# A change to a kernel

A Trainium2 kernel in raw Bass for eight cores. Each change is traced through the code before it is run; then its result is given, and at the end why.

## The inputs

From the reference program:

~~~python
kernel_name = 'mk_adj_ffn_d1_adj_r2_69e2d6'
~~~

The reference program's inputs, by name, type and shape, before any split over the cores:

~~~text
x: float32 [8, 1024, 256]
adj: int32 [8, 1024, 1024]
L0_gnn_attn_w: float32 [3, 512]
L0_gnn_attn_b: float32 [3]
L0_gnn_W1: float32 [3, 256, 1024]
L0_gnn_b1: float32 [3, 1024]
L0_gnn_W2: float32 [3, 1024, 256]
L0_gnn_b2: float32 [3, 256]
L0_gnn_g1: float32 [3, 256]
L0_gnn_beta1: float32 [3, 256]
L0_gnn_g2: float32 [3, 256]
L0_gnn_beta2: float32 [3, 256]
L0_ffn_ln_g: float32 [256]
L0_ffn_ln_b: float32 [256]
L0_ffn_attn_w: float32 [256, 256]
L0_ffn_attn_b: float32 [256]
L0_ffn_gate_w: float32 [8, 256]
L0_ffn_fc1_w: float32 [8, 1024, 256]
L0_ffn_fc1_b: float32 [8, 1024]
L0_ffn_fc2_w: float32 [8, 256, 1024]
L0_ffn_fc2_b: float32 [8, 256]
L0_ffn_next_w: float32 [256, 256]
L0_ffn_next_b: float32 [256]
~~~

## The kernel

This version passes the check below. Parts that the changes do not touch are left out, as marked.

~~~python
from contextlib import ExitStack
import concourse.bass as bass
from concourse import mybir
P = 128
F32 = mybir.dt.float32
BF16 = mybir.dt.bfloat16
F16 = mybir.dt.float16
I32 = mybir.dt.int32
ALU = mybir.AluOpType
ACT = mybir.ActivationFunctionType
CORES = 8
EPS = 1e-5
SLOPE = 0.2
NOT_NBR = 2.0 ** 100
LEAST = -(2.0 ** 120)
W_SCALE, IN_SCALE = 2.0 ** 8, 2.0 ** 4
def adj_ffn_kernel(nc, x, adj, attn_rows, attn_b, w1, w2, bias1, b2_rows, rows, norm_cols, ffn_cols, out_cols,
                   attn_w, next_w, eye, out):
    N, D = x.shape
    NT = N // P
    L = attn_rows.shape[0]
    KD = D // P
    STAGES = w1.shape[0]
    HID = w1.shape[2]
    KH = HID // P
    UR = 4
    U = UR * P
    HALVES = NT // UR
    GNN = L * HALVES
    W_SLOTS = 3
    HID_BANKS = 4
    W_CHUNK, W_BUFS = 1024, 4
    W1_CHUNKS = KD * HID // W_CHUNK
    CHUNKS = 2 * W1_CHUNKS
    assert HALVES == 2 and STAGES == L + HALVES and N == NT * P
    with ExitStack() as ctx:
        def sb(name, shape, dt=F32):
            return ctx.enter_context(nc.sbuf_tensor(name, shape, dt))
        def sem(name):
            return ctx.enter_context(nc.semaphore(name))
        X = sb("X", [P, NT, D + 1])
# ... lines 42 to 50 left out
        row_s = sb("row_s", [P, L, 4, D])
# ... lines 52 to 75 left out
        G = sb("G", [P, NT])
        H = sb("H", [P, NT])
# ... lines 78 to 83 left out
        NORMS = 4
# ... lines 85 to 110 left out
        agg = [ctx.enter_context(nc.psum_tensor(f"agg{i}", [P, 512], F32)) for i in range(UR)]
        ff = [ctx.enter_context(nc.psum_tensor(f"ff{i}", [P, 512], F32)) for i in range(2)]
        work = [ctx.enter_context(nc.psum_tensor(f"work{i}", [P, 512], F32)) for i in range(2)]
# ... lines 114 to 119 left out
        def hid_bank(u, k):
            if u < GNN:
                return ((work[0], work[1], agg[2], agg[3]), (work[0], agg[0], agg[1], work[1]))[u % HALVES][k % HID_BANKS]
            return ((work[0], work[1], agg[2], agg[3]), (work[0], work[1], agg[0], agg[1]))[u - GNN][k % HID_BANKS]
        def nbr_bank(it):
            return (agg[0], agg[1], agg[3], agg[0])[it] if it < UR else work[0]
        x_loaded = [sem(f"x_loaded{i}") for i in range(HALVES)]
        adj_loaded = [sem(f"adj_loaded{i}") for i in range(NT)]
# ... lines 128 to 147 left out
        var_ready = [sem(f"var_ready{i}") for i in range(NORMS + 1)]
        rstd_ready = [sem(f"rstd_ready{i}") for i in range(NORMS + 1)]
        shift_ready = [sem(f"shift_ready{i}") for i in range(NORMS + 1)]
        START = NORMS
        xn_ready = [sem(f"xn_ready{i}") for i in range(HALVES)]
        s_ready = sem("s_ready")
        s_done = sem("s_done")
        s_again = sem("s_again")
        k_dots_done = sem("k_dots_done")
        rows_scaled = sem("rows_scaled")
        dots_done = sem("dots_done")
        cols_ready = sem("cols_ready")
        guard_ready = sem("guard_ready")
        near_guard = sem("near_guard")
        near_h_bcast = sem("near_h_bcast")
        near_bcast = sem("near_bcast")
        near_h_copied = sem("near_h_copied")
        near_agg_done = sem("near_agg_done")
        drop_ready = sem("drop_ready")
        factor_ready = sem("factor_ready")
        near_moved = sem("near_moved")
        h_bcast = sem("h_bcast")
        bcast_done = sem("bcast_done")
        h_copied = sem("h_copied")
        t_ready = sem("t_ready")
        masked = sem("masked")
        dve_masked = sem("dve_masked")
        probs_ready = sem("probs_ready")
        agg_done = sem("agg_done")
        agg_moved = sem("agg_moved")
        h_ready = sem("h_ready")
        turn_done = sem("turn_done")
        hT_scaled = sem("hT_scaled")
        hT_high = sem("hT_high")
        hT_low = sem("hT_low")
        eb_ready = sem("eb_ready")
        w_high = sem("w_high")
        w_split = sem("w_split")
        hid_done = sem("hid_done")
        gelu_done = sem("gelu_done")
        hid_high = sem("hid_high")
        hid_low = sem("hid_low")
        sums_done = sem("sums_done")
        ff_moved = sem("ff_moved")
        z_ready = sem("z_ready")
        x_ready = sem("x_ready")
        betas_doubled = sem("betas_doubled")
        residual_ready = sem("residual_ready")
        n1_ready = sem("n1_ready")
        front_ready = sem("front_ready")
        front_done = sem("front_done")
        front_moved = sem("front_moved")
        attn_done = sem("attn_done")
        xa_split = sem("xa_split")
        yT_ready = sem("yT_ready")
        next_done = sem("next_done")
        o_gelu = sem("o_gelu")
        out_ready = sem("out_ready")
        table_loaded = sem("table_loaded")
        dve_step = sem("dve_step")
        pool_step = sem("pool_step")
        assert L == 3
        block = ctx.enter_context(nc.Block())
        def splits(l):
            return ((0, CHUNKS + W1_CHUNKS), (CHUNKS + W1_CHUNKS, 3 * CHUNKS), (3 * CHUNKS, 4 * CHUNKS),
                    (4 * CHUNKS, STAGES * CHUNKS))[l]
        DVE_MASKS = [((0,) if l == 0 else (), (3, 6) if l == 0 else (3,))[half] for l in range(L) for half in range(HALVES)]
        def masks_before(u, t, by_dve):
            by = lambda v, n: sum((i in DVE_MASKS[v]) == by_dve for i in range(n))
            return sum(by(v, NT) for v in range(u)) + by(u, t + 1)
        OUT_COLS = (((0, U),), ((0, U // 2), (U // 2, U)))
        y_bank = (ff, work)
        next_bank = ((agg[2], agg[3]), (agg[0], agg[1]))
        def half_rows(tensor, half):
            return tensor[half * U:(half + 1) * U, :].rearrange("(p q) d -> p q d", q=UR)
        def tile_cols(row, t):
            half, q = divmod(t, UR)
            return row[:, half * U:(half + 1) * U].rearrange("p (x q) -> p q x", q=UR)[:, q]
        @block.sync
        def _(sp):
            def load_chunk(c):
                s, i = divmod(c, CHUNKS)
                if c >= W_BUFS:
                    sp.wait_ge(w_split, c - W_BUFS + 1)
                if i < W1_CHUNKS:
                    k = W_CHUNK // HID
                    src = w1[s].rearrange("(k p) n -> p k n", p=P)[:, i * k:(i + 1) * k]
                else:
                    k = W_CHUNK // D
                    src = w2[s].rearrange("(k p) n -> p k n", p=P)[:, (i - W1_CHUNKS) * k:(i - W1_CHUNKS + 1) * k]
                sp.dma_start(chunk[:, c % W_BUFS].rearrange("p (k n) -> p k n", k=k), src).then_inc(chunk_in[c % W_BUFS], 16)
            sp.dma_start(x_raw[:, 0:UR], half_rows(x, 0)).then_inc(x_loaded[0], 16)
            sp.dma_start(x_raw[:, UR:NT], half_rows(x, 1)).then_inc(x_loaded[1], 16)
            for t in range(NT):
                half, q = divmod(t, UR)
                sp.dma_start(adj_in[:, (t + UR) % NT], half_rows(adj, half)[:, q]).then_inc(adj_loaded[t], 16)
            for dst, src in ((b2_rows_in, b2_rows.partition_broadcast(P)), (row_s[:], rows.partition_broadcast(P))):
                sp.dma_start(dst, src).then_inc(rows_in, 16)
            sp.dma_start(attn_row[:, 1:L], attn_rows[1:L].partition_broadcast(P)).then_inc(later_rows_in, 16)
# ... lines 247 to 252 left out
            for c in range(CHUNKS, (STAGES - 1) * CHUNKS):
                load_chunk(c)
            sp.wait_ge(guard_ready, GNN)
            for half in range(HALVES):
                sp.dma_start(x_in[:, half * UR:(half + 1) * UR], half_rows(x, half)).then_inc(xin_loaded, 16)
            for c in range((STAGES - 1) * CHUNKS, STAGES * CHUNKS):
                load_chunk(c)
            for f in range(HALVES):
                for i, (a, b) in enumerate(OUT_COLS[f]):
                    for n in range(KD):
                        sp.wait_ge(out_ready, (f + i) * KD + n + 1)
# ... lines 264 to 266 left out
        def _(pool):
            steps = [0]
            def step(ins):
                steps[0] += 1
                ins.then_inc(pool_step, 1)
                pool.wait_ge(pool_step, steps[0])
            def power(kind, a, b, count):
                which = kind % NORMS
                pool.wait_ge(var_ready[kind], count)
                step(pool.tensor_tensor(var_e[:, which, a:b], mv[:, which, a:b, 1], eps_row[:, a:b], ALU.add))
                pool.tensor_tensor(rstd[:, which, a:b], var_e[:, which, a:b], neg_half[:, a:b], ALU.pow)\
                    .then_inc(rstd_ready[kind], 1)
            def second_power(u, r):
                t = u % HALVES * UR + r
                power(1, t, t + 1, u * UR + r + 1)
                pool.wait_ge(rstd_ready[1], u * UR + r + 1)
                pool.tensor_scalar(shift[:, 1, t:t + 1], mv[:, 1, t, 0:1], rstd[:, 1, t:t + 1], -1.0, ALU.mult, ALU.mult)\
                    .then_inc(shift_ready[1], 1)
            def front_power(kind, r):
                power(kind, r, r + 1, r + 1)
            def own_edge(it):
                pool.wait_ge(nbr_made, it + 1)
                own = tile_cols(nbr[:, it], it)
                pool.tensor_tensor(own, own, off_diag[:], ALU.mult).then_inc(nbr_ready, 1)
            def mask(u, t):
                l, half = divmod(u, HALVES)
                if t in DVE_MASKS[u]:
                    return
                if l == 0:
                    pool.wait_ge(nbrt_ready, (half + 1) * UR)
                pool.wait_ge(t_ready, u * NT + t + 1)
                pool.tensor_tensor(prob[:, 1 - half, t], prob[:, 1 - half, t], nbr_t[:, t, half * U:(half + 1) * U], ALU.subtract)\
                    .then_inc(masked, 1)
            def add_b2(u, r):
                l, half = divmod(u, HALVES)
                t = half * UR + r
                pool.wait_ge(turn_done, (u + 1) * KD)
                step(pool.tensor_tensor(h[:, t], h[:, t], row_s[:, l, 0], ALU.mult))
                pool.tensor_tensor(h[:, t], h[:, t], row_s[:, l, 1], ALU.add).then_inc(eb_ready, 1)
            def affine(u, r):
                l, half = divmod(u, HALVES)
                t = half * UR + r
                pool.wait_ge(z_ready, u * UR + r + 1)
                ins = pool.tensor_tensor(X[:, t, 0:D], h[:, t], row_s[:, l, 2], ALU.mult)
                if l < L - 1:
                    ins.then_inc(x_ready, 1)
                else:
                    step(ins)
                    pool.tensor_tensor(X[:, t, 0:D], X[:, t, 0:D], x_in[:, t], ALU.add).then_inc(x_ready, 1)
            def weight_rows():
                pool.wait_ge(rows_in, 2 * 16)
                for i in range(L):
                    step(pool.tensor_tensor(row_s[:, i, 1], row_s[:, i, 1], b2_rows_in[:, i], ALU.add))
            def scaled_rows():
                pool.wait_ge(later_rows_in, 16)
                pool.wait_ge(k_dots_done, 1)
                for i in range(1, L):
                    pool.tensor_tensor(attn_row[:, i], attn_row[:, i], row_s[:, i - 1, 2].unsqueeze(1).to_broadcast([P, 2, D]), ALU.mult)\
                        .then_inc(rows_scaled, 1)
            def residual(u, r):
                l, half = divmod(u, HALVES)
                t = half * UR + r
                pool.wait_ge(x_ready, u * UR + r + 1)
                if u == r == 0:
                    pool.wait_ge(betas_doubled, 1)
                pool.tensor_tensor(h[:, t], X[:, t, 0:D], row_s[:, l, 3], ALU.add).then_inc(residual_ready, 1)
            pool.memset(neg_half[:], -0.5).then_inc(norm_consts, 1)
            pool.memset(eps_row[:], EPS).then_inc(norm_consts, 1)
# ... lines 335 to 337 left out
            pool.tensor_copy(ident16[:], ident[:]).then_inc(ident_ready, 1)
            step(pool.tensor_scalar(off_diag[:], ident[:], -1.0, 1.0, ALU.mult, ALU.add))
            power(START, UR, NT, 2)
            for it in range(NT - 1):
                own_edge(it)
            for l in range(L):
                A, B = HALVES * l, HALVES * l + 1
                for t in range(UR if l else 0, NT):
                    mask(A, t)
                    if l and t == UR:
# ... lines 348 to 354 left out
                    residual(A - 1, 1)
                for r in range(UR):
                    power(0, r, r + 1, A * UR + r + 1)
                if l:
                    residual(A - 1, 2)
                    residual(A - 1, 3)
                for r in range(UR):
                    power(0, UR + r, UR + r + 1, B * UR + r + 1)
                    if l == 0 and r == 1:
                        weight_rows()
                    if l == L - 1 and r % 2:
                        pool.wait_ge(xin_loaded, HALVES * 16)
                        for t in range(UR + 2) if r == 1 else range(UR + 2, NT):
                            step(pool.tensor_tensor(x_in[:, t], x_in[:, t], row_s[:, l, 3], ALU.add))
                if l == 0:
                    scaled_rows()
                    pool.tensor_tensor(row_s[:, 0:L - 1, 3], row_s[:, 0:L - 1, 3], row_s[:, 0:L - 1, 3], ALU.add)\
                        .then_inc(betas_doubled, 1)
                for r in range(UR):
                    add_b2(A, r)
                if l < L - 1:
                    for r in range(UR):
                        second_power(A, r)
                        add_b2(B, r)
                    for r in range(UR):
                        affine(A, r)
                        residual(A, r)
                    for do, r in ((second_power, 0), (mask, 0), (mask, 1), (second_power, 1), (affine, 0), (second_power, 2), (affine, 1),
                                  (second_power, 3), (mask, 2), (affine, 2), (mask, 3)):
                        do(B + 1 if do is mask else B, r)
                else:
                    second_power(A, 0)
                    for r in range(1, UR):
                        second_power(A, r)
                        affine(A, r - 1)
                    affine(A, UR - 1)
                    front_power(2, 0)
                    add_b2(B, 0)
                    front_power(2, 1)
                    front_power(3, 0)
                    add_b2(B, 1)
                    front_power(2, 2)
                    front_power(3, 1)
                    add_b2(B, 2)
                    front_power(2, 3)
                    front_power(3, 2)
                    add_b2(B, 3)
                    front_power(3, 3)
            for kind, r in ((1, 0), (1, 1), (0, 0), (1, 2), (0, 1), (2, 0), (1, 3), (0, 2), (2, 1), (3, 0), (0, 3), (3, 1),
                            (2, 2), (2, 3), (3, 2), (3, 3)):
                if kind == 0:
                    affine(GNN - 1, r)
                elif kind == 1:
                    second_power(GNN - 1, r)
                else:
                    power(kind, UR + r, UR + r + 1, UR + r + 1)
        @block.vector
        def _(dve):
            steps = [0]
            junk_steps = [0, 0]
            junks = [0]
            def step(ins):
                steps[0] += 1
                ins.then_inc(dve_step, 1)
                return steps[0]
            def need(n):
                dve.wait_ge(dve_step, n)
            def reduce(in0, in1, op0, op1, start, accum):
                junks[0] += 1
                slot = junks[0] % 2
                if junk_steps[slot]:
                    need(junk_steps[slot])
                n = in0.shape[-1]
                junk_steps[slot] = step(dve.tensor_tensor_reduce(junk[:, slot, 0:n], in0, in1, 1.0, start, op0, op1, accum))
                return junk_steps[slot]
            def ask_rstd(kind, t, src, done=True):
                which = kind % NORMS
                need(step(dve.bn_stats(stats[:, which, t], src)))
                ins = dve.bn_aggr(mv[:, which, t], stats[:, which, t])
                if done:
                    ins.then_inc(var_ready[kind], 1)
            def make_shift(kind, a, b):
                which = kind % NORMS
                dve.scalar_tensor_tensor(shift[:, which, a:b], mv[:, which, a:b, 0], -1.0, rstd[:, which, a:b], ALU.mult, ALU.mult)\
                    .then_inc(shift_ready[kind], 1)
            def columns(l, half):
                a, b = half * UR, (half + 1) * UR
                dve.wait_ge(s_ready, l * NT + b)
                step(dve.scalar_tensor_tensor(s8[:, a:b], s_ij[:, a:b, 1], 1.0 - SLOPE, zero_row[:, a:b], ALU.mult, ALU.add))
                step(dve.scalar_tensor_tensor(s2[:, a:b], s_ij[:, a:b, 1], SLOPE, zero_row[:, a:b], ALU.mult, ALU.add))
                dve.scalar_tensor_tensor(c8[:, a:b], s_ij[:, a:b, 0], attn_bias[:, l:l + 1], rise_row[:, a:b], ALU.add, ALU.mult)\
                    .then_inc(cols_ready, 1)
            def row_max(l, half, it):
# ... lines 448 to 452 left out
                dve.wait_ge(s_done, l * HALVES + half + 1)
                s_row = (h_bank if again else s_bank[half])[:, 0:U]
                if half:
                    need(first_max[it])
                n = reduce(s_row, nbr[:, it, half * U:(half + 1) * U], ALU.subtract, ALU.max,
                           u_half[:, 0, it:it + 1] if half else LEAST, u_half[:, half, it:it + 1])
                if not half:
                    first_max[it] = n
            first_max = [0] * NT
            LATE_ROWS = (range(UR, NT), range(UR + 2, NT), range(UR + 2, NT))
            def make_guard(a, b, um, g, h, done):
                c = c8[:, a:b]
                need(steps[0])
                step(dve.scalar_tensor_tensor(g_part[:, a:b], um, -SLOPE, c, ALU.mult, ALU.add))
                need(step(dve.scalar_tensor_tensor(h_part[:, a:b], um, -1.0, c, ALU.mult, ALU.subtract)))
                step(dve.scalar_tensor_tensor(g, um, -1.0, g_part[:, a:b], ALU.mult, ALU.min))
                dve.scalar_tensor_tensor(h, um, -SLOPE, h_part[:, a:b], ALU.mult, ALU.min).then_inc(done, 1)
            def guard(u):
                a, b = u % HALVES * UR, (u % HALVES + 1) * UR
                dve.wait_ge(cols_ready, u + 1)
                make_guard(a, b, u_half[:, 1, a:b], G[:, a:b], H[:, a:b], guard_ready)
                if u >= HALVES and u % HALVES == 0:
                    need(steps[0])
                    dve.tensor_tensor(G_drop[:], G[:, a:b], near_G[:], ALU.subtract).then_inc(drop_ready, 1)
            def guard_near(l):
                dve.wait_ge(cols_ready, l * HALVES + 1)
                make_guard(0, UR, u_half[:, 0, 0:UR], near_G[:], near_H[:], near_guard)
            def scores(u, t):
                l, half = divmod(u, HALVES)
                bank = g_bank[half]
                if l and half == 0 and t < UR:
                    bank = near_g_bank
                    if t == 0:
                        dve.wait_ge(near_bcast, l)
                        dve.wait_ge(near_h_copied, l)
                        dve.wait_ge(cols_ready, l * HALVES + 1)
                elif t == (UR if l and half == 0 else 0):
                    dve.wait_ge(bcast_done, u + 1)
                    dve.wait_ge(h_copied, u + 1)
                    dve.wait_ge(cols_ready, (l + 1) * HALVES if u else 1)
                if u == 0 and t == UR:
                    dve.wait_ge(cols_ready, HALVES)
                dve.scalar_tensor_tensor(prob[:, 1 - half, t], bank[:, 0:U], s8[:, t:t + 1], H_row[:, half], ALU.add, ALU.max)\
                    .then_inc(t_ready, 1)
                if t in DVE_MASKS[u]:
                    if u < HALVES:
                        dve.wait_ge(nbrt_ready, (half + 1) * UR)
                    dve.wait_ge(t_ready, u * NT + t + 1)
                    dve.tensor_tensor(prob[:, 1 - half, t], prob[:, 1 - half, t], nbr_t[:, t, half * U:(half + 1) * U], ALU.subtract)\
                        .then_inc(dve_masked, 1)
            def first_sums(u, rows):
                l, half = divmod(u, HALVES)
                near = l and half == 0
                done = {}
                for r in rows:
                    dve.wait_ge(agg_done, u * UR + r + 1)
                    if near:
                        dve.wait_ge(near_moved, (l - 1) * UR + r + 1)
                        dve.wait_ge(factor_ready, l)
                        done[r] = step(dve.scalar_tensor_tensor(near_sum[:, r], near_sum[:, r], factor[:, r:r + 1],
                                                                sum_bank[half][r][:, 0:D + 1], ALU.mult, ALU.add))
                sums = [near_sum[:, r] if near else sum_bank[half][r] for r in range(UR)]
                tile = [half * UR + r for r in range(UR)]
                for r in rows:
                    if near:
                        need(done[r])
                    done[r] = step(dve.reciprocal(rden[:, tile[r]:tile[r] + 1], sums[r][:, D:D + 1]))
                for r in rows:
                    need(done[r])
                    if l:
                        dve.wait_ge(residual_ready, (l - 1) * NT + tile[r] + 1)
                    dve.scalar_tensor_tensor(h[:, tile[r]], sums[r][:, 0:D], rden[:, tile[r]:tile[r] + 1],
                                             h[:, tile[r]] if l else X[:, tile[r], 0:D],
                                             ALU.mult, ALU.add).then_inc(agg_moved, 1)
                for r in rows:
                    dve.wait_ge(agg_moved, u * UR + r + 1)
                    done[r] = step(dve.bn_stats(stats[:, 0, tile[r]], h[:, tile[r]]))
                for r in rows:
                    need(done[r])
                    dve.bn_aggr(mv[:, 0, tile[r]], stats[:, 0, tile[r]]).then_inc(var_ready[0], 1)
            def first_shift(u, r):
                dve.wait_ge(rstd_ready[0], u * UR + r + 1)
                t = u % HALVES * UR + r
                make_shift(0, t, t + 1)
            def turned_low(u, d):
                l, half = divmod(u, HALVES)
                dve.wait_ge(hT_high, u * KD + d + 1)
                dve.tensor_tensor(inT[:, half, 1, d], turn_bank[half][d][:, 0:U], inT[:, half, 0, d], ALU.subtract).then_inc(hT_low, 1)
            def hidden_low(u, k):
                dve.wait_ge(hid_high, u * KH + k + 1)
                dve.tensor_tensor(hid[:, k, 1], hid_bank(u, k)[:, 0:U], hid[:, k, 0], ALU.subtract).then_inc(hid_low, 1)
            def split_low(c):
                s, i = divmod(c, CHUNKS)
                w, i = divmod(i, W1_CHUNKS)
                a, b = i * W_CHUNK, (i + 1) * W_CHUNK
                high, low = [(w1s, w2s)[w][:, s % W_SLOTS, j].rearrange("p k n -> p (k n)")[:, a:b] for j in range(2)]
                dve.wait_ge(w_high, c + 1)
                dve.scalar_tensor_tensor(low, chunk[:, c % W_BUFS], W_SCALE, high, ALU.mult, ALU.subtract).then_inc(w_split, 1)
            def second_sum(u, r):
                l, half = divmod(u, HALVES)
                t = half * UR + r
                n = u * UR + r + 1
                dve.wait_ge(sums_done, n)
                dve.wait_ge(eb_ready, n)
                dve.scalar_tensor_tensor(h[:, t], ff[r % 2][:, 0:D], 1.0 / W_SCALE, h[:, t], ALU.mult, ALU.add)\
                    .then_inc(ff_moved, 1)
            def second_stats(u, r):
                l, half = divmod(u, HALVES)
                t = half * UR + r
                dve.wait_ge(ff_moved, u * UR + r + 1)
                n = step(dve.bn_stats(stats[:, 1, t], h[:, t]))
                if l + 1 < L:
                    reduce(h[:, t], attn_row[:, l + 1, 1], ALU.mult, ALU.add, 0.0, s_raw[:, t, 1:2])
                need(n)
                dve.bn_aggr(mv[:, 1, t], stats[:, 1, t]).then_inc(var_ready[1], 1)
                if l + 1 < L:
                    reduce(h[:, t], attn_row[:, l + 1, 0], ALU.mult, ALU.add, 0.0, s_raw[:, t, 0:1])
                    need(steps[0])
                    dve.scalar_tensor_tensor(s_mid[:, t], neg_sum[:, l + 1], mv[:, 1, t, 0:1], s_raw[:, t], ALU.mult, ALU.add)\
                        .then_inc(dots_done, 1)
            def near_scores(l):
                n = (HALVES * l + 1) * UR
                dve.wait_ge(dots_done, n)
                dve.wait_ge(rstd_ready[1], n)
                dve.tensor_tensor(s_ij[:, 0:UR], s_mid[:, 0:UR], rstd[:, 1, 0:UR].unsqueeze(2).to_broadcast([P, UR, 2]), ALU.mult)\
                    .then_inc(s_ready, UR)
            def front_stats(f, r):
                dve.wait_ge(x_ready, (GNN - HALVES + f) * UR + r + 1)
                ask_rstd(2, f * UR + r, X[:, f * UR + r, 0:D])
            def front_first(f, r):
                t = f * UR + r
                dve.wait_ge(rstd_ready[2], t + 1)
                dve.tensor_scalar(h[:, t], X[:, t, 0:D], mv[:, 2, t, 0:1], rstd[:, 2, t:t + 1], ALU.subtract, ALU.mult)\
                    .then_inc(n1_ready, 1)
                dve.wait_ge(n1_ready, t + 1)
                ask_rstd(3, t, h[:, t])
            def front_shift(f, r):
                t = f * UR + r
                dve.wait_ge(rstd_ready[3], t + 1)
                make_shift(3, t, t + 1)
            def front_second(f, r):
                t = f * UR + r
                dve.wait_ge(rstd_ready[3], t + 1)
                dve.tensor_scalar(z2[:, t], h[:, t], mv[:, 3, t, 0:1], rstd[:, 3, t:t + 1], ALU.subtract, ALU.mult)\
                    .then_inc(front_ready, 1)
            def attention_out(f):
                for d in range(KD):
                    dve.wait_ge(attn_done, f * KD + d + 1)
                    dve.wait_ge(front_moved, f * 3 * KD + d + 1)
                    n = step(dve.scalar_tensor_tensor(xfT[:, d], work[d][:, 0:U], ffn_col[:, 2, d:d + 1], xfT[:, d],
                                                      ALU.add, ALU.add))
                    need(n)
                    need(step(dve.tensor_scalar(inT[:, f, 0, d], xfT[:, d], IN_SCALE, None, ALU.mult)))
                    dve.scalar_tensor_tensor(inT[:, f, 1, d], xfT[:, d], IN_SCALE, inT[:, f, 0, d], ALU.mult, ALU.subtract)\
                        .then_inc(xa_split, 1)
            def output(f):
                dve.wait_ge(front_moved, (f + 1) * 3 * KD)
                for i, (a, b) in enumerate(OUT_COLS[f]):
                    for n in range(KD):
                        dve.wait_ge(o_gelu, (f + i) * KD + n + 1)
                        dve.tensor_tensor(oT[:, f, n, a:b], oT[:, f, n, a:b], x1T[:, f, n, a:b], ALU.add).then_inc(out_ready, 1)
            def score_rows(part):
                if part == 0:
                    dve.wait_ge(rows_in, 2 * 16)
                    dve.wait_ge(later_rows_in, 16)
                    for i in range(1, L):
                        for w in range(2):
                            reduce(row_s[:, i - 1, 3], attn_row[:, i, w], ALU.mult, ALU.add, 0.0, k_dot[:, i, w:w + 1])
                    need(steps[0])
                    dve.tensor_tensor(attn_bias[:, 1:L], attn_bias[:, 1:L], k_dot[:, 1:L, 0], ALU.add).then_inc(k_dots_done, 1)
                if part == 2:
                    dve.wait_ge(rows_scaled, L - 1)
                    dve.wait_ge(k_dots_done, 1)
                    step(dve.tensor_reduce(neg_sum[:, 1:L], attn_row[:, 1:L], mybir.AxisListType.X, ALU.add))
                if part == 3:
                    need(steps[0])
                    step(dve.tensor_tensor(attn_bias[:, 1:L], attn_bias[:, 1:L], k_dot[:, 1:L, 1], ALU.add))
                    need(step(dve.tensor_scalar(neg_sum[:, 1:L], neg_sum[:, 1:L], -1.0, None, ALU.mult)))
                    need(step(dve.tensor_scalar(attn_bias8[:, 1:L], attn_bias[:, 1:L], 1.0 - SLOPE, None, ALU.mult)))
            def start_dots(w, a, b):
                for t in range(a, b):
                    reduce(x_raw[:, t], attn_row[:, 0, w], ALU.mult, ALU.add, 0.0, s_raw[:, t, w:w + 1])
            def start_shift(half):
                dve.wait_ge(rstd_ready[START], half + 1)
                make_shift(START, half * UR, (half + 1) * UR)
            def start_scores(w, a, b):
                need(steps[0])
                need(step(dve.scalar_tensor_tensor(s_mid[:, a:b, w], mv[:, 0, a:b, 0], neg_sum[:, 0, w:w + 1], s_raw[:, a:b, w],
                                                   ALU.mult, ALU.subtract)))
                dve.wait_ge(rstd_ready[START], HALVES)
                return dve.scalar_tensor_tensor(s_ij[:, a:b, w], s_mid[:, a:b, w], -1.0, rstd[:, 0, a:b], ALU.mult, ALU.mult)
# ... lines 644 to 670 left out
            for l in range(L):
                A, B = HALVES * l, HALVES * l + 1
                chunks = iter(range(*splits(l)))
                if l == 0:
# ... lines 675 to 679 left out
                    start_dots(0, UR, NT)
                    need(step(start_scores(0, UR, NT)))
                    columns(0, 1)
                    scores(A, 0)
# ... lines 684 to 691 left out
                    score_rows(0)
                else:
                    late = LATE_ROWS[l]
                    for it in range(UR):
# ... lines 696 to 710 left out
                if l == 0:
                    dve.wait_ge(consts_in, 6 * 16)
                    dve.tensor_scalar(norm_col[:], norm_col[:], IN_SCALE, None, ALU.mult).then_inc(cols_scaled, 1)
                first_sums(A, (0, 1))
                first_sums(A, (2, 3))
                for r in range(UR):
                    first_shift(A, r)
                first_sums(B, (0, 1))
                if l == 0:
                    split_low(next(chunks))
                    split_low(next(chunks))
                if 0 < l < L - 1:
                    split_low(next(chunks))
                first_shift(B, 0)
                first_shift(B, 1)
                for d in range(KD):
                    turned_low(A, d)
                first_sums(B, (2, 3))
                if l == 0:
                    split_low(next(chunks))
                for k in range(KH):
                    hidden_low(A, k)
                    if k < 2:
                        first_shift(B, 2 + k)
                    if l and 2 <= k < (5, 6)[l - 1]:
                        split_low(next(chunks))
                    elif l == 0 and k == 2:
                        split_low(next(chunks))
                    elif l == 0 and k in (4, 6):
                        score_rows(k // 2)
                turned_low(B, 0)
                for r in range(UR):
                    second_sum(A, r)
                    second_stats(A, r)
                    if r == 1:
                        turned_low(B, 1)
                    if l < 2 and r == 1:
                        split_low(next(chunks))
                if l + 1 < L:
                    near_scores(l)
                    columns(l + 1, 0)
                for k in range(KH):
                    hidden_low(B, k)
                    if l + 1 == L:
                        for do, r in (((front_stats, 0),), ((front_stats, 1),), ((front_first, 0), (front_stats, 2)), ((front_first, 1),),
                                      ((front_stats, 3),), ((front_first, 2),), ((front_first, 3),), ())[k]:
                            do(0, r)
                        if k == KH - 1:
                            for r in range(UR - 1):
                                front_shift(0, r)
                        continue
                    if k == 1:
                        split_low(next(chunks))
                    for it in ((), (), (), (0,), (1, 2), (3,), (UR,), (UR + 1,))[k]:
                        row_max(l + 1, 0, it)
                        if it == UR - 1:
                            guard_near(l + 1)
                if l + 1 == L:
                    front_shift(0, UR - 1)
                if l + 1 < L:
                    scores(HALVES * (l + 1), 0)
                for r in range(UR):
                    second_sum(B, r)
                    second_stats(B, r)
                    if l + 1 < L and r in (0, UR - 1):
                        scores(HALVES * (l + 1), 1 if r == 0 else 2)
                    elif l + 1 == L and r == 3:
                        front_stats(1, 0)
                    if l + 1 == L and r == 2:
                        attention_out(0)
                if l + 1 < L:
                    scores(HALVES * (l + 1), UR - 1)
            front_first(1, 0)
            front_stats(1, 1)
            for k, steps_between in enumerate((((front_first, 1),), ((front_stats, 2),), ((front_second, 0), (front_stats, 3)),
                                               ((front_first, 2), (front_second, 1)), ((front_first, 3),), ((front_second, 2),),
                                               ((front_second, 3),), ())):
                hidden_low(GNN, k)
                for do, r in steps_between:
                    do(1, r)
            chunks = iter(range(*splits(L)))
            for c in range(W1_CHUNKS):
                split_low(next(chunks))
            attention_out(1)
            for c in chunks:
                split_low(c)
            for k in range(KH):
                hidden_low(GNN + 1, k)
                if k == 1:
                    output(0)
            output(1)
        @block.scalar
        def _(act):
            tables = [0]
            def table(function):
                if tables[0]:
                    act.wait_ge(table_loaded, tables[0])
                act.activation(act_tick[:], tick_in[:], function).then_inc(table_loaded, 1)
                tables[0] += 1
            def normalise(kind, count, dst, src, t, done):
                which = kind % NORMS
                act.wait_ge(shift_ready[kind], count)
                act.activation(dst, src, ACT.Identity, scale=rstd[:, which, t:t + 1], bias=shift[:, which, t:t + 1])\
                    .then_inc(done, 1)
            def start_norm(t):
                normalise(START, t // UR + 1, X[:, t, 0:D], x_raw[:, t], t, xn_ready[t // UR])
            def neighbours(it):
                act.wait_ge(adj_loaded[it], 16)
                act.activation(nbr[:, it], adj_in[:, (it + UR) % NT], ACT.Relu, scale=-NOT_NBR, bias=far_col[:, 0:1]).then_inc(nbr_made, 1)
            def neighbours_turned(it):
                act.wait_ge(nbrt_done, it + 1)
                src = nbr_bank(it)[:, :].bitcast(BF16).rearrange("p (t n) -> p t n", n=P)
                act.activation(nbr_t[:, :, it * P:(it + 1) * P], src, ACT.Copy).then_inc(nbrt_ready, 1)
            def copy_h(u):
                act.wait_ge(h_bcast, u + 1)
                if u >= HALVES and u % HALVES == 0:
                    act.wait_ge(t_ready, u * NT + UR)
                act.activation(H_row[:, u % HALVES], h_bank[:, 0:U], ACT.Copy).then_inc(h_copied, 1)
            def far_scores(l, r):
                t, n = UR + r, (HALVES * l + 1) * UR + r + 1
                act.wait_ge(dots_done, n)
                act.wait_ge(rstd_ready[1], n)
                act.activation(s_ij[:, t], s_mid[:, t], ACT.Copy, scale=rstd[:, 1, t:t + 1]).then_inc(s_ready, 1)
            def far_columns(l):
                act.wait_ge(s_ready, (l + 1) * NT)
                act.activation(s8[:, UR:NT], s_ij[:, UR:NT, 1], ACT.Copy, scale=1.0 - SLOPE)
                act.activation(s2[:, UR:NT], s_ij[:, UR:NT, 1], ACT.Copy, scale=SLOPE)
                act.activation(c8[:, UR:NT], s_ij[:, UR:NT, 0], ACT.Identity, scale=1.0 - SLOPE, bias=attn_bias8[:, l:l + 1])\
                    .then_inc(cols_ready, 1)
            def copy_near_h(l):
                act.wait_ge(near_h_bcast, l)
                act.activation(H_row[:, 0], near_h_bank[:, 0:U], ACT.Copy).then_inc(near_h_copied, 1)
            def make_factor(l):
                act.wait_ge(drop_ready, l)
                act.activation(factor[:], G_drop[:], ACT.Exp).then_inc(factor_ready, 1)
            def move_near(l, r):
                act.wait_ge(near_agg_done, (l - 1) * UR + r + 1)
                act.activation(near_sum[:, r], agg[r][:, 0:D + 1], ACT.Copy).then_inc(near_moved, 1)
            def exps(u, t):
                by_dve = t in DVE_MASKS[u]
                act.wait_ge(dve_masked if by_dve else masked, masks_before(u, t, by_dve))
                act.activation(prob[:, 1 - u % HALVES, t], prob[:, 1 - u % HALVES, t], ACT.Exp, bias=s2[:, t:t + 1])\
                    .then_inc(probs_ready, 1)
            def first_norm(u, r):
                t = u % HALVES * UR + r
                normalise(0, u * UR + r + 1, h[:, t], h[:, t], t, h_ready)
            def second_norm(u, r):
                t = u % HALVES * UR + r
                if u < GNN - HALVES:
                    act.wait_ge(dots_done, u * UR + r + 1)
                normalise(1, u * UR + r + 1, h[:, t], h[:, t], t, z_ready)
            def turned(u):
                l, half = divmod(u, HALVES)
                for d in range(KD):
                    bank = turn_bank[half][d][:, 0:U]
                    act.wait_ge(turn_done, u * KD + d + 1)
                    act.activation(bank, bank, ACT.Identity, scale=norm_col[:, l, 0, d:d + 1], bias=norm_col[:, l, 1, d:d + 1])\
                        .then_inc(hT_scaled, 1)
                    act.wait_ge(hT_scaled, u * KD + d + 1)
                    act.activation(inT[:, half, 0, d], bank, ACT.Copy).then_inc(hT_high, 1)
            def gelu(u, k):
                n = u * KH + k
                stage = u // HALVES if u < GNN else L + u - GNN
                bank = hid_bank(u, k)[:, 0:U]
                act.wait_ge(hid_done, n + 1)
                act.activation(bank, bank, ACT.Gelu, bias=bias1s[:, stage, k:k + 1],
                               scale=1.0 / (W_SCALE * IN_SCALE)).then_inc(gelu_done, 1)
            def hidden_high(u, k):
                n = u * KH + k
                act.wait_ge(gelu_done, n + 1)
                act.activation(hid[:, k, 0], hid_bank(u, k)[:, 0:U], ACT.Copy).then_inc(hid_high, 1)
            def hidden(u, k):
                if k == KH - 1:
                    hidden_high(u, k - 1)
                gelu(u, k)
                if 0 < k < KH - 1:
                    hidden_high(u, k - 1)
                if k == KH - 1:
                    hidden_high(u, k)
            def split_high(c):
                s, i = divmod(c, CHUNKS)
                w, i = divmod(i, W1_CHUNKS)
                high = (w1s, w2s)[w][:, s % W_SLOTS, 0].rearrange("p k n -> p (k n)")[:, i * W_CHUNK:(i + 1) * W_CHUNK]
                act.wait_ge(chunk_in[c % W_BUFS], (c // W_BUFS + 1) * 16)
                act.activation(high, chunk[:, c % W_BUFS], ACT.Copy, scale=W_SCALE).then_inc(w_high, 1)
            def front_second(f, r):
                t = f * UR + r
                normalise(3, t + 1, z2[:, t], h[:, t], t, front_ready)
            def front_moves(f, a, b):
                for i in range(a, b):
                    which, d = divmod(i, KD)
                    act.wait_ge(front_done, f * 3 * KD + i + 1)
                    if which == 0:
                        act.activation(xfT[:, d], agg[d][:, 0:U], ACT.Copy).then_inc(front_moved, 1)
                    elif which == 1:
                        act.activation(nT[:, d], agg[2 + d][:, 0:U], ACT.Identity, scale=ffn_col[:, 0, d:d + 1],
                                       bias=ffn_col[:, 1, d:d + 1]).then_inc(front_moved, 1)
                    else:
                        act.activation(x1T[:, f, d], agg[d][:, 0:U], ACT.Copy).then_inc(front_moved, 1)
            def expert_out(f, d, i=0):
                a, b = OUT_COLS[f][i]
                act.wait_ge(sums_done, GNN * UR + (f + i) * KD + d + 1)
                act.activation(yT[:, d, a:b], y_bank[i][d][:, 0:b - a], ACT.Identity, scale=1.0 / W_SCALE, bias=out_col[:, f, d:d + 1])\
                    .then_inc(yT_ready, 1)
            def last_gelu(f, i=0):
                a, b = OUT_COLS[f][i]
                for n in range(KD):
                    act.wait_ge(next_done, (f + i) * KD + n + 1)
                    act.activation(oT[:, f, n, a:b], next_bank[i][n][:, 0:b - a], ACT.Gelu, bias=out_col[:, HALVES, n:n + 1])\
                        .then_inc(o_gelu, 1)
# ... lines 921 to 937 left out
            for l in range(L):
                A, B = HALVES * l, HALVES * l + 1
# ... lines 940 to 1039 left out
        def _(pe):
            def turn_neighbours(it):
                pe.wait_ge(nbr_ready, it + 1)
                if it == UR - 1 or it > UR:
                    pe.wait_ge(nbrt_ready, it if it > UR else 1)
                bank = nbr_bank(it)[:, :].bitcast(BF16)
                for t in range(NT):
                    ins = pe.transpose(bank[:, t * P:(t + 1) * P], tile_cols(nbr[:, it], t), ident16[:])
                ins.then_inc(nbrt_done, 1)
            def fill(count):
                for i in range(count):
                    pe.matmul(g_bank[0][:, 0:U], ident16[:], nbr[:, i % 2, 0:U], start=True, stop=True)
            def s_rows(l, half, a=0, b=UR):
                for r in range(a, b):
                    t = half * UR + r
                    pe.wait_ge(s_ready, l * NT + t + 1)
                    ins = pe.transpose(tile_cols(s_bank[half][:, 0:U], r), s_ij[:, t, 1:2].to_broadcast([P, P]), ident[:])
                if b == UR:
                    ins.then_inc(s_done, 1)
            def s_rows_again(l):
                pe.wait_ge(h_copied, HALVES * l + 1)
                for r in range(UR):
                    ins = pe.transpose(tile_cols(h_bank[:, 0:U], r), s_ij[:, r, 1:2].to_broadcast([P, P]), ident[:])
                ins.then_inc(s_again, 1)
# ... lines 1064 to 1077 left out
            def broadcast_near(l):
                pe.wait_ge(near_guard, l)
                pe.wait_ge(hT_low, l * HALVES * KD)
                pe.wait_ge(hid_low, (l * HALVES - 1) * KH + KH - 2)
                for bank, col, done in ((near_h_bank, near_H, near_h_bcast), (near_g_bank, near_G, near_bcast)):
                    for r in range(UR):
                        ins = pe.transpose(bank[:, r * P:(r + 1) * P], col[:, r:r + 1].to_broadcast([P, P]), ident[:])
                    ins.then_inc(done, 1)
# ... lines 1086 to 1108 left out
            def turn(u):
                half = u % HALVES
                pe.wait_ge(agg_moved, (u + 1) * UR)
                for d in range(KD):
                    for r in range(UR):
                        t = half * UR + r
                        if d == 0:
                            pe.wait_ge(h_ready, u * UR + r + 1)
                        ins = pe.transpose(turn_bank[half][d][:, r * P:(r + 1) * P], h[:, t, d * P:(d + 1) * P], ident[:])
                    ins.then_inc(turn_done, 1)
            PARTS = ((0, 0), (1, 0), (0, 1))
            def hidden(u, k):
# ... lines 1121 to 1123 left out
                if k == 0:
                    pe.wait_ge(w_split, stage * CHUNKS + W1_CHUNKS)
                    if u >= GNN:
                        pe.wait_ge(xa_split, (u - GNN + 1) * KD)
                if k >= HID_BANKS:
                    pe.wait_ge(hid_low, n - HID_BANKS + 1)
                if u == GNN + 1 and k == 2:
                    pe.wait_ge(front_moved, HALVES * 3 * KD)
                for i, j in PARTS:
                    for d in range(KD):
                        if k == 0 and u < GNN:
                            pe.wait_ge(hT_low if j else hT_high, u * KD + d + 1)
                        ins = pe.matmul(hid_bank(u, k)[:, 0:U], w1s[:, slot, i, d, k * P:(k + 1) * P], inT[:, half, j, d],
                                        start=(d == 0 and i + j == 0), stop=(d == KD - 1 and j == 1))
                ins.then_inc(hid_done, 1)
            FIRST_TWO = ((0, 0, KH - 2), (1, 0, KH - 4), (0, KH - 2, KH), (1, KH - 4, KH))
# ... lines 1140 to 1157 left out
            def front_turn(f, a, b):
                pe.wait_ge(front_ready, (f + 1) * UR)
                for i in range(a, b):
                    which, d = divmod(i, KD)
                    if which == 2:
                        pe.wait_ge(front_moved, f * 3 * KD + d + 1)
                    for r in range(UR):
                        t = f * UR + r
                        src = (h[:, t], z2[:, t], X[:, t, 0:D])[which]
                        dst = agg[d + 2 * (which == 1)][:, 0:U].rearrange("p (x q) -> p q x", q=UR)[:, r]
                        ins = pe.transpose(dst, src[:, d * P:(d + 1) * P], ident[:])
                    ins.then_inc(front_done, 1)
            def attention(f):
                pe.wait_ge(hid_low, (GNN + f) * KH)
                for d in range(KD):
                    for c in range(KD):
                        pe.wait_ge(front_moved, f * 3 * KD + KD + c + 1)
                        ins = pe.matmul(work[d][:, 0:U], attn_ws[:, c, d * P:(d + 1) * P], nT[:, c], start=(c == 0), stop=(c == KD - 1))
                    ins.then_inc(attn_done, 1)
            def expert_sums(f, d, i=0, first=0, last=KH):
                u, slot = GNN + f, (L + f) % W_SLOTS
                a, b = OUT_COLS[f][i]
                if first == 0:
                    if d == 0:
                        pe.wait_ge(w_split, (L + f + 1) * CHUNKS)
                    if f == 0:
                        pe.wait_ge(ff_moved, GNN * UR)
                    elif i == 0:
                        pe.wait_ge(yT_ready, d + 1)
                    else:
                        pe.wait_ge(hid_low, (GNN + HALVES) * KH)
                for k in range(first, last):
                    if i == 0:
# ... lines 1191 to 1196 left out
            def last_product(f, i=0):
                a, b = OUT_COLS[f][i]
                for c in range(KD):
                    pe.wait_ge(yT_ready, (f + i) * KD + c + 1)
                    for n in range(KD):
                        if f and c == 0 and i == 0:
                            pe.wait_ge(o_gelu, n + 1)
                        ins = pe.matmul(next_bank[i][n][:, 0:b - a], next_ws[:, c, n * P:(n + 1) * P], yT[:, c, a:b],
                                        start=(c == 0), stop=(c == KD - 1))
                        if c == KD - 1:
                            ins.then_inc(next_done, 1)
# ... lines 1208 to 1218 left out
            for l in range(L):
                A, B = HALVES * l, HALVES * l + 1
# ... lines 1221 to 1288 left out
def kernel(**inputs):
# ... lines 1290 to 1293 left out
    B, N, D = a["x"].shape
    E = a["L0_ffn_fc1_w"].shape[0]
    L = a["L0_gnn_W1"].shape[0]
    HALVES = 2
    def columns(v):
        return np.swapaxes(v.reshape(*v.shape[:-1], v.shape[-1] // P, P), -1, -2)
# ... lines 1300 to 1326 left out
    args = [nc.dram_tensor(f"in_{k}", maps[0][k].shape, mybir.dt.from_np(maps[0][k].dtype), kind="ExternalInput").ap() for k in order]
    out = nc.dram_tensor("out", (D // P, P, N), F32, kind="ExternalOutput").ap()
# ... lines 1329 to 1332 left out
~~~

## The check

Each version is built for the chip and then run in the instruction-level simulator with its race detector on. The run must end, and the outputs must be finite and agree with the reference within bounds. A version can fail by a data race, a semaphore race, a deadlock, NaN or inf, wrong values, a read of memory that it has not written, or a refusal by the build. The simulator fills memory that was never written with NaN and refuses most reads of bytes that still belong to an earlier tile. The race detector takes semaphore waits and drains, with what follows from them, as order. Queue order serves between TensorE's matmuls and transposes, except in the row-tile case below; on another engine it does not order a compute instruction's write after an earlier compute instruction's read, whatever the distance. It also counts as data races, when nothing orders them, two engines on one PSUM bank and 32-partition quadrant, reads included; two matmuls from different row tiles of one tiling mode into one bank and quadrant; and two Pool instructions in which different Q7 cores both read or both write the same 16 partitions, the cores being counted from each operand's start partition. A wait on an engine's compute instruction covers its earlier compute instructions. Most reads of SBUF or PSUM bytes last written under another tensor's name are refused, padding included.

## Change 1, to the kernel above

~~~diff
--- before.py
+++ after.py
@@ -181,6 +181,7 @@
         hT_high = sem("hT_high")
         hT_low = sem("hT_low")
         eb_ready = sem("eb_ready")
+        eb_last = sem("eb_last")
         w_high = sem("w_high")
         w_split = sem("w_split")
         hid_done = sem("hid_done")
@@ -388,18 +389,8 @@
                         second_power(A, r)
                         affine(A, r - 1)
                     affine(A, UR - 1)
-                    front_power(2, 0)
-                    add_b2(B, 0)
-                    front_power(2, 1)
-                    front_power(3, 0)
-                    add_b2(B, 1)
-                    front_power(2, 2)
-                    front_power(3, 1)
-                    add_b2(B, 2)
-                    front_power(2, 3)
-                    front_power(3, 2)
-                    add_b2(B, 3)
-                    front_power(3, 3)
+                    for kind, r in ((2, 0), (2, 1), (3, 0), (2, 2), (3, 1), (2, 3), (3, 2), (3, 3)):
+                        front_power(kind, r)
             for kind, r in ((1, 0), (1, 1), (0, 0), (1, 2), (0, 1), (2, 0), (1, 3), (0, 2), (2, 1), (3, 0), (0, 3), (3, 1),
                             (2, 2), (2, 3), (3, 2), (3, 3)):
                 if kind == 0:
@@ -553,7 +544,10 @@
                 t = half * UR + r
                 n = u * UR + r + 1
                 dve.wait_ge(sums_done, n)
-                dve.wait_ge(eb_ready, n)
+                if u < GNN - 1:
+                    dve.wait_ge(eb_ready, n)
+                else:
+                    dve.wait_ge(eb_last, r + 1)
                 dve.scalar_tensor_tensor(h[:, t], ff[r % 2][:, 0:D], 1.0 / W_SCALE, h[:, t], ALU.mult, ALU.add)\
                     .then_inc(ff_moved, 1)
             def second_stats(u, r):
@@ -570,6 +564,12 @@
                     need(steps[0])
                     dve.scalar_tensor_tensor(s_mid[:, t], neg_sum[:, l + 1], mv[:, 1, t, 0:1], s_raw[:, t], ALU.mult, ALU.add)\
                         .then_inc(dots_done, 1)
+            def add_b2(u, r):
+                l, half = divmod(u, HALVES)
+                t = half * UR + r
+                dve.wait_ge(turn_done, (u + 1) * KD)
+                need(step(dve.tensor_tensor(h[:, t], h[:, t], row_s[:, l, 0], ALU.mult)))
+                dve.tensor_tensor(h[:, t], h[:, t], row_s[:, l, 1], ALU.add).then_inc(eb_last, 1)
             def near_scores(l):
                 n = (HALVES * l + 1) * UR
                 dve.wait_ge(dots_done, n)
@@ -744,6 +744,9 @@
                     second_stats(A, r)
                     if r == 1:
                         turned_low(B, 1)
+                    if l + 1 == L and r:
+                        for q in ((), (0,), (1,), (2, 3))[r]:
+                            add_b2(B, q)
                     if l < 2 and r == 1:
                         split_low(next(chunks))
                 if l + 1 < L:
@@ -753,7 +756,7 @@
                     hidden_low(B, k)
                     if l + 1 == L:
                         for do, r in (((front_stats, 0),), ((front_stats, 1),), ((front_first, 0), (front_stats, 2)), ((front_first, 1),),
-                                      ((front_stats, 3),), ((front_first, 2),), ((front_first, 3),), ())[k]:
+                                      ((front_stats, 3),), ((front_first, 2),), (), ((front_first, 3),))[k]:
                             do(0, r)
                         if k == KH - 1:
                             for r in range(UR - 1):
@@ -782,9 +785,9 @@
                     scores(HALVES * (l + 1), UR - 1)
             front_first(1, 0)
             front_stats(1, 1)
-            for k, steps_between in enumerate((((front_first, 1),), ((front_stats, 2),), ((front_second, 0), (front_stats, 3)),
-                                               ((front_first, 2), (front_second, 1)), ((front_first, 3),), ((front_second, 2),),
-                                               ((front_second, 3),), ())):
+            for k, steps_between in enumerate(((), ((front_first, 1),), ((front_stats, 2),),
+                                               ((front_second, 0), (front_stats, 3)), ((front_first, 2),),
+                                               ((front_second, 1), (front_first, 3)), ((front_second, 2),), ((front_second, 3),))):
                 hidden_low(GNN, k)
                 for do, r in steps_between:
                     do(1, r)
~~~

### Trace

1. The diff, in order.
   - Hunk 1 adds semaphore `eb_last`.
   - Hunk 2 removes Pool's four `add_b2(B, r)` for l = 2 and keeps the eight `front_power` calls in their former relative order.
   - Hunk 3: `second_sum` waits `eb_ready` for u < 5, and `eb_last >= r + 1` for u = 5.
   - Hunk 4 adds a Vector `add_b2`: two in-place `tensor_tensor` on `h[:, t]` with `row_s[:, l, 0]` and `row_s[:, l, 1]`.
   - Hunk 5 calls it for l = 2 inside the `second_sum(A, r)` loop: q = 0 at r = 1, q = 1 at r = 2, q = 2 and 3 at r = 3.
   - Hunk 6 moves `front_first(0, 3)` from the slot after `hidden_low(B, 6)` to the slot after `hidden_low(B, 7)`.
   - Hunk 7 shifts the f = 1 front steps later among `hidden_low(GNN, k)`.

2. Constants. L = 3, HALVES = 2, so GNN = 6; UR = 4. The per-k tuples have eight entries indexed by k in `range(KH)`, so KH = 8. OUT_COLS, `front_moves` and the two-bank `ff` and `work` use fit KD = 2. At l = 2, A = 4 and B = 5.

3. Counts on `eb_ready`. Pool's increments are now A and B for l = 0 and 1, 16 in all, then four for u = 4: 20. The highest printed wait is u = 4, r = 3: n = 4*4+3+1 = 20. Met. `eb_last` receives one increment per q in the order 0, 1, 2, 3, all from the Vector engine; the waits are 1, 2, 3, 4 at u = 5. The add for q = 3 is issued before the loop over `second_sum(B, r)`. Both increments and waits are in one queue's program, and wait r + 1 can be met only by the first r + 1 increments, since a wait on an engine's compute instruction covers its earlier compute instructions. No other increment meets it. The left-out lines could hold another wait on `eb_ready`; none is printed.

4. Does `turn_done >= 12` block the Vector queue for ever? `add_b2(5, 0)` waits `(u + 1) * KD` = 12. Just before it, at r = 1, comes `turned_low(B, 1)`, which waits `hT_high >= 5*2+1+1 = 12`. ACT's `turned(5)` raises that only after `turn_done >= 5*2+1+1 = 12`. So the new wait is already met on arrival, at r = 1 and later. It adds no edge to the dependency graph that the queue did not have. This line closes the deadlock question.

5. Ordering of `h[:, 4..7]`. Earlier touches at u = 5: the Vector engine writes h in `first_sums`, reads it with `bn_stats` (a step that is then waited), ACT's `first_norm` rewrites it in place and raises `h_ready`, and PE's `turn(5)` reads it. PE waits `h_ready >= 5*4+r+1` for every r at d = 0, then raises `turn_done` on the last transpose of each d. At 12 both d passes have finished for all four tiles. So the first multiply comes after the ACT write and all PE reads of tiles 4 to 7. The write follows every reader.

6. Within `add_b2`: the multiply increments `dve_step` and `need` waits for that count. The second instruction reads finished bytes and increments `eb_last`. `second_sum(5, r)` waits for it before reading and overwriting `h[:, t]`. Could the skipped step counter upset `junk_steps` or other `need` calls? `step` advances the count once per increment, and the unnumbered add increments only `eb_last`. The count stays exact.

7. Operand `row_s`. `row_s[:, 2, 0]` is DMA data; the Vector engine waited `rows_in >= 32` in `score_rows(0)`. `row_s[:, 2, 1]` is rewritten by Pool in `weight_rows` through `step`, so Pool waits for it. Pool's later `add_b2` for u = 0 raises `eb_ready`, and the Vector engine waits on that in `second_sum(0, 0)`, long before l = 2. Pool's doubling of `row_s[:, 0:L-1, 3]` is a different row. Reads of row_s 1 are ordered after the writes.

8. Legality of the new instructions: [P, D] operands in SBUF, all starting at partition 0. Both tensor inputs share a quadrant, so the Trainium skill's VectorE page on held instructions and hangs gives no hazard for them. The names `turn_done`, `row_s` and `eb_last` exist in the closure. One more semaphore on a list of well under two hundred stays inside the 256 on the core, of which some are reserved.

9. What Pool loses: the four waits `turn_done >= 12`, the four `pool_step` waits inside `step`, and eight ops. Which later Pool instruction relied on them? `front_power` waits `var_ready[2]` or `var_ready[3]` at count r + 1 and touches `var_e` and `rstd` columns of which = 2 and 3. `affine(5, r)` reads `h[:, t]` and waits `z_ready >= 20+r+1`, which ACT raises after `shift_ready[1]`, after `var_ready[1]`, after `ff_moved`. That chain includes the new `add_b2` through `eb_last`. `second_power(5, 0)` waits `var_ready[1] >= 21`. Nothing rests on the removed waits.

10. Writes of X by `affine(5, r)` overwrite `X[:, 4..7, 0:D]`. Their earlier readers at l = 2 are the aggregates (partly left out) and Pool's own `residual(3, r)`; z_ready at 21 and above descends from `agg_moved`, `agg_done` and `residual_ready` through the same chain. That order survives.

11. Hunk 6. Vector order for f = 0 was stats 0, 1, first 0, stats 2, first 1, stats 3, first 2, first 3; it stays so. `front_first(0, 3)` waits `rstd_ready[2] >= 4`; Pool's (2, 3) needs `var_ready[2] >= 4` from stats 3 at k = 4, and before it Pool needs (3, 1), from first 1 at k = 3. Available. Pool's (3, 3) now comes later, after `hidden_low(B, 7)`. Does anything needed for that hidden block wait on it? `front_shift(0, 0..2)` was already after `hidden_low(B, 7)`, and ACT's `front_second(0, r)` waits on `shift_ready[3]`; so no ACT consumer could be upstream of hidden 7 before. `front_shift(0, 3)` waits `rstd_ready[3] >= 4` and comes after the move. No cycle from printed lines.

12. Hunk 7. Old order: first 1, stats 2, second 0, stats 3, first 2, second 1, first 3, second 2, second 3. New order: k = 1 first 1; 2 stats 2; 3 second 0, stats 3; 4 first 2; 5 second 1, first 3; 6 second 2; 7 second 3. Identical, so Pool's (2, r), (3, r) sequence still matches. New edge: `front_ready` = 8 now comes after `hidden_low(6, 7)`, formerly after `hidden_low(6, 6)`. On ACT, `hid_high` for k = 6 is raised inside `hidden(u, 7)`, directly before gelu 7, so ACT could not wait on f = 1 turns between them. On PE, a `front_turn(1, ...)` issued before `hidden(6, 7)` would close a cycle; PE's main order is left out. Such a placement would stall PE before its last hidden product, and no printed line calls for it.

13. Weighing. No fault follows from the printed lines. The riskiest new access is the Vector engine's in-place multiply on `h[:, 4..7]` at l = 2, closed by `dve.wait_ge(turn_done, (u + 1) * KD)` together with PE's `h_ready` waits. The residual risk is the unseen PE order around `front_turn(1)` or an unseen wait on `eb_ready`. The version is expected to pass.

Verdict before the run: it passes the check (chance of passing: 86 in 100).

### Result

The version passed the check. It also gave the right result on a Trainium2 chip.

## Why change 1 passed

A near version failed with a semaphore race:

~~~text
SemaphoreRace: DVE (I-1883) waits for semaphore $180 eb_ready >= 19, which can be met by Pool (I-617) (incremented it to 19) and also by DVE (I-1880) (incremented it to 21): on hardware the wait may pass after either.
~~~

From that version to this one:

~~~diff
--- before.py
+++ after.py
@@ -182,4 +182,5 @@
         hT_low = sem("hT_low")
         eb_ready = sem("eb_ready")
+        eb_last = sem("eb_last")
         w_high = sem("w_high")
         w_split = sem("w_split")
@@ -544,5 +545,8 @@
                 n = u * UR + r + 1
                 dve.wait_ge(sums_done, n)
-                dve.wait_ge(eb_ready, n)
+                if u < GNN - 1:
+                    dve.wait_ge(eb_ready, n)
+                else:
+                    dve.wait_ge(eb_last, r + 1)
                 dve.scalar_tensor_tensor(h[:, t], ff[r % 2][:, 0:D], 1.0 / W_SCALE, h[:, t], ALU.mult, ALU.add)\
                     .then_inc(ff_moved, 1)
@@ -566,5 +570,5 @@
                 dve.wait_ge(turn_done, (u + 1) * KD)
                 need(step(dve.tensor_tensor(h[:, t], h[:, t], row_s[:, l, 0], ALU.mult)))
-                dve.tensor_tensor(h[:, t], h[:, t], row_s[:, l, 1], ALU.add).then_inc(eb_ready, 1)
+                dve.tensor_tensor(h[:, t], h[:, t], row_s[:, l, 1], ALU.add).then_inc(eb_last, 1)
             def near_scores(l):
                 n = (HALVES * l + 1) * UR
~~~

The change splits the eight `add_b2` calls of the last layer between engines. Pool still does those of u = 4, and the Vector engine does those of u = 5, starting inside the `second_sum(A, r)` loop. The easiest place to break was the counter.

In the near version the Vector engine's final add also raised `eb_ready`. `second_sum(4, 2)` waits for 4*4+2+1 = 19, and `add_b2(5, 0)` is issued before it, after `second_stats(4, 1)`. The message shows this: Pool (I-617) made the count 19, DVE (I-1880) made it 21, and DVE (I-1883) waits for 19. The code orders that DVE increment only after counts up to 18. If Pool's third add is late, the DVE increment could itself produce 19, and `h[:, 2]` would be read before Pool finished. That consequence was not run. The message reports a semaphore race, since the DVE increment is ordered neither after the wait nor after all the increments that the wait counted.

Here `.then_inc(eb_last, 1)` and `dve.wait_ge(eb_last, r + 1)` keep the printed producers apart. `eb_ready` gets 16 + 4 = 20 increments, all from Pool, and its highest wait is 20. `eb_last` gets four, in the order 0, 1, 2, 3.

The data is also ordered: `dve.wait_ge(turn_done, (u + 1) * KD)` is 12, reached after PE read all four tiles that ACT had normalised.

The trace in hindsight. The forecast was right. Step 3 decided it: it counted 20 Pool increments on `eb_ready` against a highest wait of 20, and gave the four `eb_last` waits a single source. It did not describe what sharing one counter would do, which the near version's message shows. Steps 4 and 5 closed the deadlock and the overwrite of `h[:, 4..7]`, and both recount correctly to 12. Steps 3, 10 and 12 left doubts on omitted lines: another `eb_ready` wait, earlier readers of X, and PE's order around `front_turn(1, ...)`. The check's pass settles these for the simulator. The chip run shows a right result there, but does not by itself prove every order.

To carry over. When part of a counted series of steps moves to another engine that runs ahead, check whether its increments can meet a wait meant for the first engine's remaining ones. Then check that each semaphore's increments and highest wait still match.
